# LoRA-conditioned linear folded into top-1 routed low-rank FFN with residual

A Trainium2 kernel in Tile, and a series of changes to it. Each change is traced through the code, then its result is given.

The kernel first folds the weight `w` with the projection `proj` into sixteen 136-column blocks, accumulated by `fold_w` in six PSUM banks, and adds the first batch's adapter product to them. The main loop then runs over 32 token tiles in half steps `n`: `heads` multiplies the transposed `x` by the current batch's matrix `ms`, `route` picks one expert on the vector engine, and `delta` multiplies the routed heads by `fb`. `fold_adapter` builds the matrix of the next batch in two `ps_o` tiles and in columns of four other PSUM banks, alternating between `ms[0]` and `ms[1]`. PSUM passes from the early pools `ps_s` and `ps_h` to two pair pools, each opened by the first `pair_pool(z)` call for it, which closes the older context. Under `tc.manual_schedule()` each engine follows the order of the code, and dependency tracking over the tiles inserts the waits between engines.

## The reference

~~~python
import numpy as np
import jax
import jax.numpy as jnp
def _softmax(x, axis=-1):
    return jax.nn.softmax(x, axis=axis)
def _gelu(x):
    return jax.nn.gelu(x, approximate=True)
def _silu(x):
    return jax.nn.silu(x)
def _sigmoid(x):
    return jax.nn.sigmoid(x)
def _layernorm(x, axis=-1, eps=1e-05):
    m = jnp.mean(x, axis=axis, keepdims=True)
    v = jnp.var(x, axis=axis, keepdims=True)
    return (x - m) / jnp.sqrt(v + eps)
def _scatter_add(tgt, idx, src, axis=0):
    return tgt.at[idx].add(src)
def _segment_sum(src, seg, n):
    return jax.ops.segment_sum(src, seg, n)
kernel_name = 'mk_adaln_ffn_d1_seqx_r2_2e9d1d'
def setup_inputs(seed: int=0):
    np.random.seed(seed)
    _w = jnp.asarray
    def _rec_inputs():
        import jax
        import jax.numpy as jnp
        _rk = jax.random.key(seed)
        x = -0.000125 + 0.9999 * jax.random.normal(jax.random.fold_in(_rk, 1), (8, 512, 2048), jnp.float32)
        _lenS = 512 - jax.random.randint(jax.random.fold_in(_rk, 7), (8,), 0, max(1, 512 // 4) + 1, jnp.int32)
        _lenS2 = 512 - jax.random.randint(jax.random.fold_in(_rk, 8), (8,), 0, max(1, 512 // 4) + 1, jnp.int32)
        itok_B_0_23 = jax.random.randint(jax.random.fold_in(_rk, 11), (8,), 0, 24, jnp.int32)
        return (x, itok_B_0_23)
    x, itok_B_0_23 = _rec_inputs()
    def _L0_cond_setup():
        import jax, jax.numpy as jnp
        import numpy as np
        R = 16
        ALPHA = 32
        SCALING = ALPHA / R
        SLOTS = 32
        IN_F = 2048
        OUT_F = 2048
        B, T = (8, 512)
        key = jax.random.key(seed)
        k1, k2, k3, k4, k5, k6 = jax.random.split(key, 6)
        x = jax.random.normal(k1, (B, T, IN_F), dtype=jnp.float32)
        adapter_mapping = jax.random.randint(k2, (B,), 0, SLOTS, dtype=jnp.int32)
        W = jax.random.normal(k3, (OUT_F, IN_F), dtype=jnp.float32) * 0.02
        b = jax.random.normal(k4, (OUT_F,), dtype=jnp.float32) * 0.02
        lora_As = jax.random.normal(k5, (SLOTS, IN_F, R), dtype=jnp.float32) * 0.02
        lora_Bs = jax.random.normal(k6, (SLOTS, R, OUT_F), dtype=jnp.float32) * 0.02
        return {'x': x, 'adapter_mapping': adapter_mapping, 'W': W, 'b': b, 'lora_As': lora_As, 'lora_Bs': lora_Bs}
    _L0_cond_all = _L0_cond_setup()
    _L0_cond_in = {k: v for k, v in _L0_cond_all.items() if k in ('W', 'b', 'lora_As', 'lora_Bs')}
    del _L0_cond_all
    def _L0_ffn_setup():
        import jax, jax.numpy as jnp
        import numpy as np
        R = 16
        LORA_ALPHA = 16
        SCALING = LORA_ALPHA / R
        key = jax.random.key(seed)
        kx, kr, ka = jax.random.split(key, 3)
        B, S, D, DO, E = (4, 1024, 2048, 2048, 8)
        x = jax.random.normal(kx, (B, S, D), dtype=jnp.float32)
        bound_r = 1.0 / np.sqrt(D)
        route_w = jax.random.uniform(kr, (E, D), jnp.float32, -bound_r, bound_r)
        bound_a = 1.0 / np.sqrt(D)
        A = jax.random.uniform(ka, (E, R, D), jnp.float32, -bound_a, bound_a)
        kb = jax.random.fold_in(key, 7)
        Bw = jax.random.normal(kb, (E, DO, R), dtype=jnp.float32) * 0.02
        return {'x': x, 'route_w': route_w, 'A': A, 'Bw': Bw}
    _L0_ffn_all = _L0_ffn_setup()
    _L0_ffn_in = {k: v for k, v in _L0_ffn_all.items() if k in ('route_w', 'A', 'Bw')}
    del _L0_ffn_all
    return {'x': x, 'itok_B_0_23': itok_B_0_23, 'L0_cond_W': _L0_cond_in['W'], 'L0_cond_b': _L0_cond_in['b'], 'L0_cond_lora_As': _L0_cond_in['lora_As'], 'L0_cond_lora_Bs': _L0_cond_in['lora_Bs'], 'L0_ffn_route_w': _L0_ffn_in['route_w'], 'L0_ffn_A': _L0_ffn_in['A'], 'L0_ffn_Bw': _L0_ffn_in['Bw']}
def reference(x, itok_B_0_23, L0_cond_W, L0_cond_b, L0_cond_lora_As, L0_cond_lora_Bs, L0_ffn_route_w, L0_ffn_A, L0_ffn_Bw):
    import jax
    import jax.numpy as jnp
    def _L0_cond_ref(x, adapter_mapping, W, b, lora_As, lora_Bs):
        import jax, jax.numpy as jnp
        import numpy as np
        R = 16
        ALPHA = 32
        SCALING = ALPHA / R
        SLOTS = 32
        IN_F = 2048
        OUT_F = 2048
        B, T = (8, 512)
        base_out = jnp.einsum('bti,oi->bto', x, W) + b
        A = lora_As[adapter_mapping]
        Bm = lora_Bs[adapter_mapping]
        lora_h = jnp.einsum('bti,bir->btr', x, A)
        lora_out = jnp.einsum('btr,bro->bto', lora_h, Bm)
        return base_out + lora_out * SCALING
    def _L0_ffn_ref(x, route_w, A, Bw):
        import jax, jax.numpy as jnp
        import numpy as np
        R = 16
        LORA_ALPHA = 16
        SCALING = LORA_ALPHA / R
        logits = jnp.einsum('bsd,ed->bse', x, route_w)
        topk_v, topk_idx = jax.lax.top_k(logits, 1)
        E = logits.shape[-1]
        route_weight = jax.nn.one_hot(topk_idx[..., 0], E, dtype=logits.dtype) * topk_v
        h = jnp.einsum('bsd,erd->bser', x, A)
        wh = route_weight[..., None] * h
        out = jnp.einsum('bser,eor->bso', wh, Bw) * SCALING
        return out
    x = x + _L0_ffn_ref(_L0_cond_ref(x, itok_B_0_23, L0_cond_W, L0_cond_b, L0_cond_lora_As, L0_cond_lora_Bs), L0_ffn_route_w, L0_ffn_A, L0_ffn_Bw)
    return x
_drawn_inputs = setup_inputs
def setup_inputs(seed=0):
    import zlib
    import numpy as np
    out = dict(_drawn_inputs(seed))
    spreads = {}
    factors = {'L0_cond_b': 8.0, 'L0_cond_lora_As': 4.418, 'L0_cond_lora_Bs': 4.377}
    for name, (base, spread) in spreads.items():
        noise = np.random.default_rng([zlib.crc32(name.encode()), seed]).standard_normal(out[name].shape)
        drawn = base * np.exp(spread * noise) if base else spread * noise
        out[name] = jnp.asarray(drawn.astype(out[name].dtype))
    for name, factor in factors.items():
        out[name] = (out[name] * factor).astype(out[name].dtype)
    return out
~~~

## The kernel

This version passes the check below.

~~~python
from contextlib import ExitStack
import concourse.bass as bass
import concourse.tile as tile
from concourse import mybir
from concourse.bass import ds, ts
from concourse.masks import make_identity
from concourse._compat import with_exitstack
F32 = mybir.dt.float32
I32 = mybir.dt.int32
ALU = mybir.AluOpType
AX = mybir.AxisListType
COND_SCALING = 2.0
@with_exitstack
def kernel_body(
    ctx: ExitStack,
    tc: tile.TileContext,
    x: bass.AP,
    itok: bass.AP,
    w: bass.AP,
    bias: bass.AP,
    cond_a: bass.AP,
    cond_b: bass.AP,
    proj: bass.AP,
    ffn_b: bass.AP,
    out: bass.AP,
):
    nc = tc.nc
    P = 128
    Q = 32
    NQ = P // Q
    B, T, D = x.shape
    DO = w.shape[0]
    NP = proj.shape[1]
    ER = ffn_b.shape[0]
    E = NP - ER
    R = ER // E
    NJ = D // P
    NO = DO // P
    DQ = D // NQ
    TPB = T // P
    NT = B * TPB
    TPU = 2
    NU = NT // TPU
    XB = 5
    HJ = NJ // 2
    HN = D // 512 // 2
    assert B * R == P and ER == P and DO == D and B == 2 * NQ
    const = ctx.enter_context(tc.tile_pool(name="const", bufs=1))
    xpool = ctx.enter_context(tc.tile_pool(name="xpool", bufs=1))
    qpool = ctx.enter_context(tc.tile_pool(name="qpool", bufs=2))
    tpool = ctx.enter_context(tc.tile_pool(name="tpool", bufs=3))
    small = ctx.enter_context(tc.tile_pool(name="small", bufs=2))
    wctx = ctx.enter_context(ExitStack())
    wpool = wctx.enter_context(tc.tile_pool(name="wpool", bufs=1))
    sctx = ctx.enter_context(ExitStack())
    ps_s = sctx.enter_context(
        tc.tile_pool(name="ps_s", bufs=2, space=bass.MemoryType.PSUM, side="right")
    )
    ps_c = wctx.enter_context(tc.tile_pool(name="ps_c", bufs=1, space=bass.MemoryType.PSUM))
    ctx.enter_context(tc.manual_schedule())
    warm = const.tile([P, P], F32, name="warm")
    nc.vector.memset(warm, 1.0)
    warm_a = const.tile([P, 2], F32, name="warm_a")
    nc.vector.memset(warm_a[:, :1], 1.0)
    it_i = const.tile([P, B], I32, name="it_i")
    pj = wpool.tile([P, NO, NP], F32, name="pj")
    proj_v = proj.rearrange("(c p) e -> p c e", p=P)
    def load_pj(c0, c1, eng=nc.sync):
        eng.dma_start(out=pj[:, c0:c1, :], in_=proj_v[:, c0:c1, :])
    w_tiles = []
    def load_w(oc, parts=1):
        wt = wpool.tile([P, D], F32, tag="w", bufs=6, name=f"w_{oc}")
        for k in range(parts):
            cols = ts(k, D // parts)
            nc.sync.dma_start(out=wt[:, cols], in_=w[ts(oc, P), cols])
        w_tiles.append(wt)
    load_pj(0, 1, nc.scalar)
    load_w(0, 2)
    load_w(1, 2)
    load_pj(3, 5)
    load_w(2)
    load_pj(5, 8)
    load_w(3)
    x_tiles = {}
    xpools = {k: xpool for k in range(3)}
    def load_x(u):
        xt = xpools[u % XB].tile([P, TPU, D], F32, tag=f"x{u % XB}", name=f"x_{u}")
        for k in range(TPU):
            b, r = divmod(TPU * u + k, TPB)
            nc.sync.dma_start(out=xt[:, k, :], in_=x[b, ts(r, P), :])
        x_tiles[u] = xt
    ident = const.tile([P, P], F32, name="ident")
    make_identity(nc, ident)
    nc.scalar.copy(warm_a[:, 1:2], warm_a[:, :1])
    load_pj(1, 2, nc.scalar)
    load_pj(2, 3, nc.scalar)
    ones = nc.const_aps.tensor(1.0, [P, P])
    pm = ps_s.tile([P, P], F32, tag="s", name="pm")
    for _ in range(11):
        nc.tensor.matmul(pm, ones, ones, start=True, stop=True)
    own_i = const.tile([P, B], I32, name="own_i")
    nc.gpsimd.iota(own_i, pattern=[[-R, B]], base=0, channel_multiplier=1)
    rank_i = const.tile([P, E], I32, name="rank_i")
    nc.gpsimd.iota(rank_i, pattern=[[-1, E]], base=E, channel_multiplier=0)
    own = const.tile([P, B], F32, name="own")
    nc.vector.tensor_copy(own, own_i)
    ge0 = const.tile([P, B], F32, name="ge0")
    nc.vector.tensor_scalar(ge0, own, 0.0, None, ALU.is_ge)
    mask = const.tile([P, B], F32, name="mask")
    nc.vector.tensor_scalar(mask, own, float(R - 1), None, ALU.is_le)
    nc.vector.tensor_tensor(mask, mask, ge0, ALU.mult)
    rank = const.tile([P, E], F32, name="rank")
    nc.vector.tensor_copy(rank, rank_i)
    ad_b = tpool.tile([P, NJ, P], F32, tag="t", name="ad_b").rearrange("p j a -> p (j a)")
    ad_ar = qpool.tile([P, 2, D], F32, tag="q", name="ad_ar")[:, 0, :]
    fb = const.tile([P, D], F32, name="fb")
    bias_o = const.tile([P, NO], F32, name="bias_o")
    brow_f = const.tile([P, 1], F32, name="brow_f")
    def load_adapters_b():
        it_f = const.tile([P, B], F32, name="it_f")
        nc.vector.tensor_scalar(it_f, it_i, float(R), None, ALU.mult)
        row_f = const.tile([P, B], F32, name="row_f")
        nc.vector.tensor_tensor(row_f, it_f, own, ALU.add)
        nc.vector.tensor_tensor(row_f, row_f, mask, ALU.mult)
        nc.vector.tensor_reduce(brow_f, row_f, AX.X, ALU.add)
        brow_i = const.tile([P, 1], I32, name="brow_i")
        nc.vector.tensor_copy(brow_i, brow_f)
        nc.gpsimd.indirect_dma_start(
            out=ad_b,
            out_offset=None,
            in_=cond_b,
            in_offset=bass.IndirectOffsetOnAxis(ap=brow_i, axis=0),
        )
    def load_adapters_a():
        arow_i = const.tile([P, 1], I32, name="arow_i")
        nc.vector.tensor_copy(arow_i, brow_f)
        nc.gpsimd.indirect_dma_start(
            out=ad_ar,
            out_offset=None,
            in_=cond_a,
            in_offset=bass.IndirectOffsetOnAxis(ap=arow_i, axis=0),
        )
    half = const.tile([P, 2], F32, name="half")
    def fill_constants():
        nc.vector.tensor_reduce(
            half, mask.rearrange("p (k h) -> p h k", h=2), AX.X, ALU.add
        )
        nc.vector.tensor_scalar(half, half, COND_SCALING, None, ALU.mult)
    JC = NJ * 3 // 4
    parts = (JC, NJ - JC)
    def at(j):
        q, n = divmod(j, NQ)
        return (1, q) if n == 3 else (0, 3 * q + n)
    HQ = NQ // 2
    bank_js = {}
    for q in range(NQ):
        bank_js[q] = [NQ * q + n for n in range(3)]
        if q % HQ == HQ - 1:
            bank_js[NQ + q // HQ] = [NQ * (q - 1) + 3, NQ * q + 3]
    cs = [const.tile([P, n, NP], F32, name=f"c_{n}") for n in parts]
    ms = {0: [const.tile([P, n, NP], F32, name=f"m0_{n}") for n in parts]}
    ad_q = const.tile([P, NQ, 5, P], F32, name="ad_q")
    def spread_a(q, k, copy):
        src = ad_ar[ts(k, Q), :].rearrange("p (j a) -> p j a", a=P)
        dst = ad_q[ts(q, Q), k]
        copy(dst[:, :NQ], src[:, ts(q, NQ)])
        if k == 0 and q % HQ == 0:
            copy(dst[:, NQ:], src[:, ds(NQ * (q + 2) - 1, 1)])
    bq = tpool.tile([P, NQ, DQ], F32, tag="t", name="bq")
    ad_bT = tpool.tile([P, NJ, P], F32, tag="t", name="ad_bT")
    g4 = const.tile([P, B, NP], F32, name="g4")
    c0b = const.tile([P, NP], F32, name="c0b")
    GRP = 512 // NP
    def turn(dst, src, h):
        nc.vector.transpose(
            dst[:, ts(h, HJ), :].rearrange("p j (g t) -> p g j t", t=Q),
            src.rearrange("p g (j a) -> p g j a", a=Q)[:, :, ts(h, HJ), :],
        )
    xq_tiles = {}
    moves = [(g, i) for i in range(NQ) for g in range(NQ)]
    def shuffle(u, ms, copy):
        if not ms:
            return
        if u not in xq_tiles:
            xq_tiles[u] = qpool.tile([P, TPU, NQ, DQ], F32, tag="q", name=f"xq_{u}")
        for g, i in ms:
            src = x_tiles[u][ts(g, Q), :, :].rearrange("p k (j i a) -> p k j i a", i=NQ, a=Q)
            copy(
                xq_tiles[u][ts(i, Q), :, g, :].rearrange("p k (j a) -> p k j a", a=Q),
                src[:, :, :, i, :],
            )
    xT_tiles = {}
    def turn_x(t, h):
        if t >= NT:
            return
        if h == 0:
            xT_tiles[t] = tpool.tile([P, NJ, P], F32, tag="t", name=f"xT_{t}")
        u, k = divmod(t, TPU)
        turn(xT_tiles[t], xq_tiles[u][:, k], h)
    pcs = [ps_c.tile([P, GRP, NP], F32, name=f"pc_{z}") for z in range(len(bank_js))]
    paced = const.tile([P, 2], F32, name="paced")
    def chunk_w(oc):
        nc.scalar.copy(paced[:, :1], w_tiles[oc][:, D - 1 :])
        nc.vector.tensor_copy(paced[:, 1:], w_tiles[oc][:, D - 1 :])
        if oc + 4 < NO:
            if oc in (2, 3):
                load_pj(4 * oc, 4 * oc + 4)
            load_w(oc + 4)
    def place(m, js):
        part, n = at(js[0])
        return m[part][:, ds(n, len(js)), :]
    def fold_w(oc, within=None):
        for k, (z, js) in enumerate(bank_js.items()):
            for n, j in enumerate(js):
                nc.tensor.matmul(
                    pcs[z][:, n, :],
                    w_tiles[oc][:, ts(j, P)],
                    pj[:, oc, :],
                    start=(oc == 0 and n == 0),
                    stop=(oc == NO - 1),
                    skip_group_check=True,
                )
            if oc == NO - 1:
                nc.scalar.copy(place(cs, js), pcs[z][:, : len(js), :])
            if k == 2 and within:
                within()
    bp = wpool.tile([P, NP], F32, name="bp")
    def fold_bias(js):
        for j in js:
            if j == 0:
                nc.vector.tensor_scalar(bp, pj[:, 0, :], bias_o[:, :1], None, ALU.mult)
            else:
                nc.vector.scalar_tensor_tensor(
                    bp, pj[:, j, :], bias_o[:, j : j + 1], bp, ALU.mult, ALU.add
                )
    def spread_b(ms, copy):
        for g, i in ms:
            src = ad_b[ts(g, Q), :].rearrange("p (c i a) -> p c i a", i=NQ, a=Q)
            copy(bq[ts(i, Q), g].rearrange("p (c a) -> p c a", a=Q), src[:, :, i, :])
    def project_bias():
        pb = ps_s.tile([P, NP], F32, tag="s", name="pb")
        nc.tensor.matmul(pb, warm, bp, start=True, stop=True)
        nc.vector.tensor_copy(c0b, pb)
    pg = ps_s.tile([P, NP], F32, tag="s", name="pg")
    def project_adapters():
        for j in range(NO):
            nc.tensor.matmul(
                pg, ad_bT[:, j, :], pj[:, j, :], start=(j == 0), stop=(j == NO - 1)
            )
    def spread_g(ks):
        for k in ks:
            for q in range(NQ):
                nc.vector.tensor_tensor(
                    g4[ts(q, Q), 2 * k : 2 * k + 2, :],
                    pg[ts(k, Q), :].unsqueeze(1).to_broadcast([Q, 2, NP]),
                    half[ts(k, Q), :].unsqueeze(2).to_broadcast([Q, 2, NP]),
                    ALU.mult,
                )
    def adapter_product(b, out, q, n, start=True):
        nc.tensor.matmul(
            out,
            ad_q[ts(q, Q), b // 2, n, :],
            g4[ts(q, Q), b, :],
            start=start,
            stop=True,
            skip_group_check=not start,
            tile_position=(q * Q, 0),
        )
    def first_products():
        for n in range(3):
            for q in range(NQ):
                adapter_product(0, pcs[q][:, n, :], q, n, start=False)
        for n in range(2):
            for k in range(2):
                adapter_product(0, pcs[NQ + k][:, n, :], k * HQ, 3 + n, start=False)
        copies = (nc.vector.tensor_copy, nc.scalar.copy)
        cuts = ((0, 0, 1), (0, 1, 2), *((z, 0, len(bank_js[z])) for z in range(1, NQ + 2)))
        for k, (z, n0, n) in enumerate(cuts):
            js = bank_js[z][n0 : n0 + n]
            copies[k % 2](place(ms[0], js), pcs[z][:, ds(n0, n), :])
    chunk_w(0)
    for oc in range(NO):
        if oc + 1 < NO:
            chunk_w(oc + 1)
        if oc in (12, 13):
            spread_g((2 * (oc - 12), 2 * (oc - 12) + 1))
        fold_w(
            oc,
            project_bias if oc == 13 else None,
        )
        if oc == 1:
            nc.scalar.dma_start(out=it_i, in_=itok.to_broadcast([P, B]))
        if oc == 2:
            fill_constants()
        if oc == 3:
            nc.vector.memset(bias_o, 0.0)
            nc.gpsimd.dma_start(out=bias_o, in_=bias)
        if oc == 4:
            load_adapters_b()
        if oc == 6:
            load_adapters_a()
        if oc == 7:
            fold_bias(range(HJ))
        if oc == 8:
            load_x(0)
            for k in range(NQ):
                for q in range(3):
                    spread_a(q, k, nc.gpsimd.tensor_copy)
            shuffle(0, moves[6:], nc.gpsimd.tensor_copy)
        if oc in (8, 9):
            ms_b = moves[oc % 2 :: 2]
            spread_b(ms_b[:2], nc.scalar.copy)
            spread_b(ms_b[2:], nc.vector.tensor_copy)
        if oc in (10, 11):
            turn(ad_bT, bq, oc - 10)
        if oc == 11:
            for k in range(NQ):
                spread_a(3, k, nc.scalar.copy)
            nc.sync.dma_start(out=fb, in_=ffn_b)
            load_x(1)
            load_x(2)
            fold_bias(range(HJ, NJ))
            project_adapters()
        if oc in (12, 13, 14):
            shuffle(0, moves[2 * (oc - 12) : 2 * (oc - 11)], nc.scalar.copy)
        if oc == 14:
            for h in range(2):
                turn_x(0, h)
    first_products()
    wctx.close()
    ps_o = ctx.enter_context(tc.tile_pool(name="ps_o", bufs=2, space=bass.MemoryType.PSUM))
    hctx = ctx.enter_context(ExitStack())
    ps_h = hctx.enter_context(tc.tile_pool(name="ps_h", bufs=2, space=bass.MemoryType.PSUM))
    xpool2 = ctx.enter_context(tc.tile_pool(name="xpool2", bufs=1))
    ms[1] = [xpool2.tile([P, n, NP], F32, name=f"m1_{n}") for n in parts]
    small2 = ctx.enter_context(tc.tile_pool(name="small2", bufs=2))
    xpools.update({k: xpool2 for k in range(3, XB)})
    ph_tiles = {}
    wh_tiles = {}
    wq_tiles = {}
    pw_tiles = {}
    whT_tiles = {}
    po_tiles = {}
    def batch_of(t):
        return t // TPB
    NS = 6
    pools = {}
    def pair_pool(z):
        if z not in pools:
            (hctx if z else sctx).close()
            pools[z] = ctx.enter_context(
                tc.tile_pool(
                    name=f"ps_2{z}",
                    bufs=1,
                    space=bass.MemoryType.PSUM,
                    side="left" if z else "right",
                    reuse_waits="tile",
                )
            )
        return pools[z].tile([P, TPU, 512], F32, tag=f"h{z}", name=f"ph_{z}")
    def pair_of(t):
        return divmod(t, TPU) if t < NT - 1 else (NU, 0)
    def place_heads(t):
        if t < NS:
            if t not in ph_tiles:
                pool, tag = (ps_h, "h") if t else (ps_s, "s")
                ph_tiles[t] = pool.tile([P, 512], F32, tag=tag, name=f"ph_{t}")
            return ph_tiles[t]
        u, k = pair_of(t)
        if (u,) not in ph_tiles:
            ph_tiles[u,] = pair_pool((u - NS // TPU) % 2)
        return ph_tiles[u,][:, k, :]
    def heads(t, j0, j1):
        m = ms[batch_of(t) % 2]
        ph = place_heads(t)[:, :NP]
        for j in range(j0, j1):
            nc.tensor.matmul(
                ph,
                xT_tiles[t][:, j, :],
                place(m, (j,))[:, 0, :],
                start=(j == 0),
                stop=(j == NJ - 1),
            )
    def route_one(t):
        ph = place_heads(t)[:, :NP]
        nc.vector.tensor_tensor(ph, ph, c0b, ALU.add)
        top = small.tile([P, 1], F32, tag="top", name=f"top_{t}")
        nc.vector.tensor_reduce(top, ph[:, ER:NP], AX.X, ALU.max)
        key = small.tile([P, E], F32, tag="key", name=f"key_{t}")
        nc.vector.scalar_tensor_tensor(key, ph[:, ER:NP], top, rank, ALU.is_equal, ALU.mult)
        win = small.tile([P, 1], F32, tag="win", name=f"win_{t}")
        nc.vector.tensor_reduce(win, key, AX.X, ALU.max)
        rw = small.tile([P, E], F32, tag="rw", name=f"rw_{t}")
        nc.vector.tensor_scalar(rw, key, win, top, ALU.is_equal, ALU.mult)
        wh = small2.tile([P, TPU, ER], F32, tag="wh", name=f"wh_{t}")[:, :1, :]
        nc.vector.tensor_tensor(
            wh[:, 0, :].rearrange("p (e r) -> p e r", r=R),
            ph[:, :ER].rearrange("p (e r) -> p e r", r=R),
            rw.unsqueeze(2).to_broadcast([P, E, R]),
            ALU.mult,
        )
        wh_tiles[t] = wh
    def route(ts_):
        if len(ts_) == 1:
            return route_one(ts_[0])
        n = len(ts_)
        ph = ph_tiles[ts_[0] // TPU,][:, :, :NP]
        nc.vector.tensor_tensor(ph, ph, c0b.unsqueeze(1).to_broadcast([P, n, NP]), ALU.add)
        top, win = [
            small.tile([P, TPU], F32, tag=tag, name=f"{tag}_{ts_[0]}")
            for tag in ("top2", "win2")
        ]
        key = small.tile([P, TPU, E], F32, tag="key2", name=f"key_{ts_[0]}")
        wh = small2.tile([P, TPU, ER], F32, tag="wh", name=f"wh_{ts_[0]}")
        def wide(a):
            return a.unsqueeze(2).to_broadcast([P, n, E])
        nc.vector.tensor_reduce(top, ph[:, :, ER:NP], AX.X, ALU.max)
        nc.vector.tensor_tensor(key, ph[:, :, ER:NP], wide(top), ALU.is_equal)
        nc.vector.tensor_tensor(key, key, rank.unsqueeze(1).to_broadcast([P, n, E]), ALU.mult)
        nc.vector.tensor_reduce(win, key, AX.X, ALU.max)
        nc.vector.tensor_tensor(key, key, wide(win), ALU.is_equal)
        nc.vector.tensor_tensor(key, key, wide(top), ALU.mult)
        nc.vector.tensor_tensor(
            wh.rearrange("p k (e r) -> p k e r", r=R),
            ph[:, :, :ER].rearrange("p k (e r) -> p k e r", r=R),
            key.unsqueeze(3).to_broadcast([P, n, E, R]),
            ALU.mult,
        )
        wh_tiles[ts_[0]] = wh
    def fold_adapter(b, t):
        if t + 1 < NS:
            lasts = [ps_s.tile([P, 512], F32, tag="s", name=f"pa_{b}_{k}") for k in range(2)]
            lasts += [place_heads(t + k) for k in range(2)]
        else:
            lasts = [place_heads(t + k) for k in (-1, 0, 2, 1)]
        lasts = [bank[:, ds(NP + E, NP)] for bank in lasts]
        banks = []
        for k in range(2):
            po = ps_o.tile([P, HN, 512], F32, tag="o", name=f"po_{b}_{k}")
            banks += [
                po[:, n, : GRP * NP].rearrange("p (j e) -> p j e", e=NP) for n in range(HN)
            ]
        for q in reversed(range(NQ)):
            adapter_product(b, lasts[q], q, 3)
        for n in range(3):
            for q in range(NQ):
                adapter_product(b, banks[q][:, n, :], q, n)
        m = ms[b % 2]
        for q in reversed(range(NQ)):
            nc.scalar.copy(m[1][:, q, :], lasts[q])
        for q in range(NQ):
            js = bank_js[q]
            if q < 2:
                nc.vector.tensor_tensor(place(m, js), place(cs, js), banks[q], ALU.add)
            else:
                nc.scalar.copy(place(m, js), banks[q])
    def add_c(b):
        m = ms[b % 2]
        for js in (bank_js[2], bank_js[3]):
            nc.gpsimd.tensor_tensor(place(m, js), place(m, js), place(cs, js), ALU.add)
        nc.gpsimd.tensor_tensor(m[1], m[1], cs[1], ALU.add)
    groups = [(t,) for t in range(NS)]
    groups += [(t, t + 1) for t in range(NS, NT - TPU, TPU)] + [(NT - 2,), (NT - 1,)]
    groups = {g[-1]: g for g in groups}
    def turn_heads(t):
        if t < NS - 1:
            pw = ps_s.tile([P, P], F32, tag="s", name=f"pw_{t}")
        else:
            pw = place_heads(t)[:, ds(NP, P)]
        nc.tensor.transpose(pw, wh_tiles.pop(t)[:, 0, :], ident)
        pw_tiles[t] = pw
    def new_whT(g):
        whT = small2.tile([P, TPU, P], F32, tag="whT", bufs=3, name=f"whT_{g[0]}")
        for k, t in enumerate(g):
            whT_tiles[t] = whT[:, k, :]
        return whT[:, : len(g), :]
    def keep_heads(t):
        nc.scalar.copy(new_whT((t,))[:, 0, :], pw_tiles.pop(t))
    def move_heads(g):
        wh = wh_tiles.pop(g[0])
        wq = small2.tile([P, TPU, P], F32, tag="wq", name=f"wq_{g[0]}")[:, : len(g), :]
        for m, (q, i) in enumerate(moves):
            copy = nc.scalar.copy if m % 2 and m > 2 else nc.gpsimd.tensor_copy
            copy(wq[ts(i, Q), :, ts(q, Q)], wh[ts(q, Q), :, ts(i, Q)])
        wq_tiles[g[0]] = wq
    def turn_moved(g):
        whT = new_whT(g)
        nc.vector.transpose(
            whT.rearrange("p k t -> p (k t)"),
            wq_tiles.pop(g[0]).rearrange("p k a -> p (k a)"),
        )
    ends = {
        (NT - 2, 0): ((1, 512), (0, 512)),
        (NT - 2, 1): (("o", 512), ("o", 512)),
        (NT - 1, 0): ((1, 512), (0, 512)),
        (NT - 1, 1): (("o", 512), ("o", 256), (1, 256)),
    }
    def delta(t, h):
        c0 = h * D // 2
        po_tiles[t, h] = pieces = []
        if (t, h) in ends:
            c = c0
            for tag, n in ends[t, h]:
                pe = (
                    ps_o.tile([P, HN, 512], F32, tag="o", name="pe_o")
                    if tag == "o"
                    else pair_pool(tag)
                )
                pieces.append((ds(c, n), pe[:, 0, :n]))
                c += n
            cuts = pieces
        else:
            po = ps_o.tile([P, HN, 512], F32, tag="o", name=f"po_{t}_{h}")
            cuts = [(ds(c0 + 512 * k, 512), po[:, k, :]) for k in range(HN)]
            pieces.append((ds(c0, D // 2), po.rearrange("p n d -> p (n d)")))
        for cols, part in cuts:
            nc.tensor.matmul(part, whT_tiles[t], fb[:, cols], start=True, stop=True)
    def add_delta(t, h):
        u, k = divmod(t, TPU)
        for m, (cols, part) in enumerate(po_tiles.pop((t, h))):
            xs = x_tiles[u][:, k, cols]
            nc.vector.tensor_tensor(xs, xs, part, ALU.add)
            if (t, h) in ends:
                store(t, cols, nc.scalar if t == NT - 1 and m % 2 else nc.sync)
            elif t >= NT - 4:
                store(t, cols)
            elif h == 1:
                store(t, ds(0, D))
    def store(t, cols, eng=nc.sync):
        u, k = divmod(t, TPU)
        b, r = divmod(t, TPB)
        eng.dma_start(out=out[b, ts(r, P), cols], in_=x_tiles[u][:, k, cols])
    def shuffle_slot(n):
        u, k = divmod(n + 6, 4)
        if 0 < u < NU:
            ms = moves[4 * k : 4 * k + 4]
            na = 3 if k == 2 else 2
            shuffle(u, ms[na:], nc.gpsimd.tensor_copy)
            return u, ms[:na]
        return u, ()
    for u in range(3, XB):
        load_x(u)
    for n in (-2, -1):
        shuffle(*shuffle_slot(n), nc.gpsimd.tensor_copy)
    folds = {8 * b + (3 if b else 5): b + 1 for b in range(B - 1)}.get
    adds_c = {8 * b + (5 if b else 6): b + 1 for b in range(B - 1)}.get
    lags = {5: 4, 11: 6}
    lag, LAG = 3, 6
    due = {}
    done = 0
    for n in range(2 * NT + LAG):
        end = done if folds(n) else max(done, min(n - lag + 1, 2 * NT))
        due[n] = [divmod(p, 2) for p in range(done, end)]
        done = end
        lag = lags.get(n, lag)
    for n in range(2 * NT + LAG + 1):
        t, h = divmod(n, 2)
        if t < NT:
            heads(t, h * HJ, h * HJ + HJ // 2)
            if n == 3:
                turn_heads(0)
            heads(t, h * HJ + HJ // 2, (h + 1) * HJ)
        for p in due.get(n - 1, ())[-1:]:
            add_delta(*p)
        turn_x(t + 1, h)
        if h == 1 and 0 < t < NS:
            keep_heads(t - 1)
        if n == 2 * NS + 3:
            keep_heads(NS - 1)
        if h == 1 and t > NS and t - 1 in groups:
            turn_moved(groups[t - 1])
        if folds(n):
            fold_adapter(folds(n), t)
        if h == 1 and t in groups:
            route(groups[t])
        u, ms_u = shuffle_slot(n)
        shuffle(u, ms_u, nc.gpsimd.tensor_copy if n == 2 else nc.scalar.copy)
        if h == 0 and t > NS and t - 1 in groups:
            move_heads(groups[t - 1])
        if adds_c(n):
            add_c(adds_c(n))
        for p in due.get(n, ())[:-1]:
            delta(*p)
            add_delta(*p)
        for p in due.get(n, ())[-1:]:
            delta(*p)
        if h == 0 and 1 < t < NS:
            turn_heads(t - 1)
        if n == 2 * NS + 1:
            turn_heads(NS - 1)
        for q, r in due.get(n - 2, ()):
            u, k = divmod(q, TPU)
            if r == 1 and k == TPU - 1 and u + XB < NU:
                load_x(u + XB)
def kernel(
    x,
    itok_B_0_23,
    L0_cond_W,
    L0_cond_b,
    L0_cond_lora_As,
    L0_cond_lora_Bs,
    L0_ffn_route_w,
    L0_ffn_A,
    L0_ffn_Bw,
):
    import numpy as np
    import concourse.bacc as bacc
    from concourse.bass_utils import run_bass_kernel_spmd
    slots, d, r = L0_cond_lora_As.shape
    e, do, _ = L0_ffn_Bw.shape
    laid = {
        "x": np.asarray(x),
        "itok": np.asarray(itok_B_0_23).reshape(1, -1),
        "w": np.asarray(L0_cond_W),
        "bias": np.asarray(L0_cond_b).reshape(-1, 128).T,
        "cond_a": np.asarray(L0_cond_lora_As).transpose(0, 2, 1).reshape(slots * r, d),
        "cond_b": np.asarray(L0_cond_lora_Bs).reshape(slots * r, -1),
        "proj": np.concatenate(
            [np.asarray(L0_ffn_A).reshape(e * r, -1), np.asarray(L0_ffn_route_w)]
        ).T,
        "ffn_b": np.asarray(L0_ffn_Bw).transpose(0, 2, 1).reshape(e * r, do),
    }
    nc = bacc.Bacc("TRN2", target_bir_lowering=False, num_devices=1)
    arrays, args = {}, []
    for name, a in laid.items():
        a = np.ascontiguousarray(a)
        arrays[f"in_{name}_dram"] = a
        args.append(
            nc.dram_tensor(
                f"in_{name}_dram", a.shape, mybir.dt.from_np(a.dtype), kind="ExternalInput"
            ).ap()
        )
    args.append(nc.dram_tensor("out_0_dram", x.shape, F32, kind="ExternalOutput").ap())
    with tile.TileContext(nc) as tc:
        kernel_body(tc, *args)
    res = run_bass_kernel_spmd(nc, [arrays], core_ids=[0])
    return res.results[0]["out_0_dram"]
~~~

## The check

Each version is built for the chip and then run in the instruction-level simulator with its race detector on. The run must end, and the outputs must be finite and agree with the reference within bounds. A version can fail by a data race (a PSUM bank conflict among them), a semaphore race, a deadlock, NaN or inf, wrong values, a read of memory that it has not written, or a refusal by the build. The simulator fills memory that was never written with NaN and refuses most reads of bytes that still belong to an earlier tile. Tile gives a tile its slot at its first write; tiles of one tag take their slots in the order in which the code first writes them, while other ready work may be reordered; a deadlock over slots is found when the kernel is built.

## Change 1, to the kernel above

~~~diff
--- before.py
+++ after.py
@@ -74,8 +74,10 @@
             cols = ts(k, D // parts)
             nc.sync.dma_start(out=wt[:, cols], in_=w[ts(oc, P), cols])
         w_tiles.append(wt)
-    load_pj(0, 1, nc.scalar)
+    load_pj(0, 1)
     load_w(0, 2)
+    load_pj(1, 2, nc.scalar)
+    load_pj(2, 3, nc.scalar)
     load_w(1, 2)
     load_pj(3, 5)
     load_w(2)
@@ -563,10 +565,8 @@
         for p in due.get(n - 1, ())[-1:]:
             add_delta(*p)
         turn_x(t + 1, h)
-        if h == 1 and 0 < t < NS:
+        if h == 1 and 0 < t <= NS:
             keep_heads(t - 1)
-        if n == 2 * NS + 3:
-            keep_heads(NS - 1)
         if h == 1 and t > NS and t - 1 in groups:
             turn_moved(groups[t - 1])
         if folds(n):
@@ -584,10 +584,8 @@
             add_delta(*p)
         for p in due.get(n, ())[-1:]:
             delta(*p)
-        if h == 0 and 1 < t < NS:
+        if h == 0 and 1 < t <= NS:
             turn_heads(t - 1)
-        if n == 2 * NS + 1:
-            turn_heads(NS - 1)
         for q, r in due.get(n - 2, ()):
             u, k = divmod(q, TPU)
             if r == 1 and k == TPU - 1 and u + XB < NU:
~~~

The change issues early loads of `pj` slices 0 to 2 among the first `load_w` calls, and moves `turn_heads(NS - 1)` and `keep_heads(NS - 1)` into the general conditions. Two things are to be checked: whether `fold_w` reads `pj[:, 1:3]` properly ordered against both loads of it, and whether the columns `pw_tiles[5]` takes in `ph_5` are free of `fold_adapter`'s `lasts` by then.

Slices 1 and 2 of `pj` are now loaded twice on the scalar queue: between `load_w(0, 2)` and `load_w(1, 2)`, and again after the `warm_a` copy. Both loads fetch the same part of `proj_v`, and both precede `chunk_w(0)` and every `fold_w` in the code. Access tracking makes the second write wait for the first, and the matmuls of `fold_w(1)` and `fold_w(2)` wait for the second. `load_pj(0, 1)` heads the sync queue with nothing ahead of it. The reads are ordered after both loads.

`fold_adapter(2, 5)` runs at `n` = 11 and puts `lasts[1]` in columns 144 to 279 of `ph_5`. The scalar copy of `lasts[1]` into `m[1]` and then `route((5,))` are emitted in the same step. `turn_heads(5)` now runs at `n` = 12 and writes columns 136 to 263, after those tracked reads; `keep_heads(5)` follows at `n` = 13. `delta(5, 0)` first needs `whT_5` at `n` = 16, and `pair_pool(1)` closes `hctx` at `n` = 16 too. The columns are free in time.

Verdict: it passes the check.

Result: the version passed the check.

## Change 2, on top of change 1

~~~diff
--- before.py
+++ after.py
@@ -94,8 +94,6 @@
     ident = const.tile([P, P], F32, name="ident")
     make_identity(nc, ident)
     nc.scalar.copy(warm_a[:, 1:2], warm_a[:, :1])
-    load_pj(1, 2, nc.scalar)
-    load_pj(2, 3, nc.scalar)
     ones = nc.const_aps.tensor(1.0, [P, P])
     pm = ps_s.tile([P, P], F32, tag="s", name="pm")
     for _ in range(11):
@@ -345,7 +343,7 @@
     po_tiles = {}
     def batch_of(t):
         return t // TPB
-    NS = 6
+    NS = 8
     pools = {}
     def pair_pool(z):
         if z not in pools:
@@ -370,7 +368,7 @@
             return ph_tiles[t]
         u, k = pair_of(t)
         if (u,) not in ph_tiles:
-            ph_tiles[u,] = pair_pool((u - NS // TPU) % 2)
+            ph_tiles[u,] = pair_pool(u % 2)
         return ph_tiles[u,][:, k, :]
     def heads(t, j0, j1):
         m = ms[batch_of(t) % 2]
@@ -430,7 +428,7 @@
         )
         wh_tiles[ts_[0]] = wh
     def fold_adapter(b, t):
-        if t + 1 < NS:
+        if t < NS:
             lasts = [ps_s.tile([P, 512], F32, tag="s", name=f"pa_{b}_{k}") for k in range(2)]
             lasts += [place_heads(t + k) for k in range(2)]
         else:
@@ -546,7 +544,6 @@
         shuffle(*shuffle_slot(n), nc.gpsimd.tensor_copy)
     folds = {8 * b + (3 if b else 5): b + 1 for b in range(B - 1)}.get
     adds_c = {8 * b + (5 if b else 6): b + 1 for b in range(B - 1)}.get
-    lags = {5: 4, 11: 6}
     lag, LAG = 3, 6
     due = {}
     done = 0
@@ -554,7 +551,8 @@
         end = done if folds(n) else max(done, min(n - lag + 1, 2 * NT))
         due[n] = [divmod(p, 2) for p in range(done, end)]
         done = end
-        lag = lags.get(n, lag)
+        if folds(n):
+            lag = min(lag + 1, LAG)
     for n in range(2 * NT + LAG + 1):
         t, h = divmod(n, 2)
         if t < NT:
~~~

The change drops the later loads of `pj` slices 1 and 2, raises `NS` to 8, picks pair pools by `u % 2`, and steps `lag` at each fold. Two things are to be checked: whether every `ps_s` tile, `pa_2_0` and `pa_2_1` included, is finished when `pair_pool(0)` closes `sctx`, and whether each `whT` is kept before the `delta` that the new `lag` schedules.

With `NS` = 8, the first pair tile is asked for by `heads(8)` at `n` = 16, where `u` = 4 gives `pair_pool(0)`. Before that, `fold_adapter(2, 5)` at `n` = 11 meets `t < NS` and puts `pa_2_0` and `pa_2_1` in `ps_s`; `keep_heads(4)` in that step has already read `pw_4`, and the scalar copies of `lasts` read both `pa` tiles. The last `ps_s` tile is `pw_6`, written at `n` = 14 and kept at `n` = 15. All accesses precede the close of `sctx`. `pw_7` lies in `ph_7`, is kept at `n` = 17, and `pair_pool(1)` comes at `n` = 19.

`lag` becomes 4 after `n` = 5, 5 after 11 and 6 after 19. `keep_heads(t)` runs at `n` = 2t + 3. The first deltas of tiles 0 to 7 fall at 3, 6, 8, 10, 13, 15, 17 and 20, against keeps at 3, 5, 7, 9, 11, 13, 15 and 17; at `n` = 3 the keep comes first in the body. Pair (8, 9) is turned at 21 and used at 22. Slices 1 and 2 of `pj` keep their early loads.

Verdict: it passes the check.

Result: the version passed the check.

## Change 3, on top of change 1

~~~diff
--- before.py
+++ after.py
@@ -74,10 +74,8 @@
             cols = ts(k, D // parts)
             nc.sync.dma_start(out=wt[:, cols], in_=w[ts(oc, P), cols])
         w_tiles.append(wt)
-    load_pj(0, 1)
+    load_pj(0, 1, nc.scalar)
     load_w(0, 2)
-    load_pj(1, 2, nc.scalar)
-    load_pj(2, 3, nc.scalar)
     load_w(1, 2)
     load_pj(3, 5)
     load_w(2)
@@ -370,7 +368,7 @@
             return ph_tiles[t]
         u, k = pair_of(t)
         if (u,) not in ph_tiles:
-            ph_tiles[u,] = pair_pool((u - NS // TPU) % 2)
+            ph_tiles[u,] = pair_pool(u % 2)
         return ph_tiles[u,][:, k, :]
     def heads(t, j0, j1):
         m = ms[batch_of(t) % 2]
~~~

The change restores the initial `pj` and `w` load order and selects the pair pool by `u % 2` while `NS` stays 6. Two things are to be checked: whether `pj[:, 1:3]` is still loaded before `fold_w` reads it, and whether all uses of `ph_4` and `ph_5` are over when the first `pair_pool` call closes the context that holds their pool.

`load_pj(1, 2, nc.scalar)` and `load_pj(2, 3, nc.scalar)` still follow the `warm_a` copy, ahead of `chunk_w(0)`. Nothing before them on the scalar queue waits for a fold, so `fold_w(1)` and `fold_w(2)` find their slices loaded.

At `n` = 11, `fold_adapter(2, 5)` has `t + 1` = 6, so `lasts` is `place_heads` of 4, 5, 7 and 6. `ph_4` and `ph_5` hold the two banks of `ps_h`. For tile 7, `u` = 3 and `u % 2` = 1, so `pair_pool(1)` closes `hctx`. Of eight banks, `ps_o` has four and the open `ps_s` two; the new two-bank tile lands on those of `ph_4` and `ph_5` and needs both released.

Its first write is the product for `q` = 3, first in `reversed(range(NQ))`. The release of `ph_5` and `ph_4` needs the products for `q` = 1 and 0, and later `turn_heads(5)`. Those stand behind `q` = 3 on the tensor queue, and the Trainium skill's page "TensorE: Matmul & The Clock Gate" says matmuls start in program order. The head product waits for products that wait behind it.

Verdict: it deadlocks.

Result: the version deadlocked.

~~~text
DeadlockException: Deadlock detected!
  line 630, in kernel: with tile.TileContext(nc) as tc:
~~~

## Change 4, on top of change 2

~~~diff
--- before.py
+++ after.py
@@ -184,11 +184,7 @@
         if u not in xq_tiles:
             xq_tiles[u] = qpool.tile([P, TPU, NQ, DQ], F32, tag="q", name=f"xq_{u}")
         for g, i in ms:
-            src = x_tiles[u][ts(g, Q), :, :].rearrange("p k (j i a) -> p k j i a", i=NQ, a=Q)
-            copy(
-                xq_tiles[u][ts(i, Q), :, g, :].rearrange("p k (j a) -> p k j a", a=Q),
-                src[:, :, :, i, :],
-            )
+            copy(xq_tiles[u][ts(i, Q), :, g, :], x_tiles[u][ts(g, Q), :, ts(i, DQ)])
     xT_tiles = {}
     def turn_x(t, h):
         if t >= NT:
~~~

The change makes `shuffle` copy a contiguous block of `DQ` columns per move instead of gathering every fourth group of `Q` columns. Two things are to be checked: whether the sixteen `moves` still write every element of `xq_tiles[u]` that `turn_x` reads, and whether the `x` feature that `turn` puts at each partition and block `j` of `xT_tiles` matches the feature in `place(m, (j,))`.

`moves` holds all sixteen pairs of `g` and `i`. Each move writes partitions 32i to 32i + 31 of `xq_tiles[u]`, both `k`, group `g` and all 512 columns. Together they cover 128 partitions, 2 tiles, 4 groups and 512 columns. `turn_x` reads no unwritten element, and each source block of `DQ` columns lies inside `x`.

In the version it starts from, column 32j + a of `xq` at partition block i held feature 128j + 32i + a. Now it holds feature 512i + 32j + a. `turn` is unchanged: it moves column 32j + a of block i to partition 32i + a of block `j` in `xT_tiles`. `fold_w` still builds block `j` from `w_tiles[oc][:, ts(j, P)]`, so `place(m, (j,))` has feature 128j + 32i + a at that partition.

The two agree only where 480i = 96j, that is `j` = 5i. That is 4 of the 64 combinations of `i` and `j`. In the other 60, `heads` multiplies an `x` feature by another feature's row, so the heads and the expert choice are wrong, and the added deltas with them.

Verdict: it gives wrong values.

Result: the version gave wrong values.

~~~text
output 0 (8, 512, 2048): relative error 5.014e-01 (under 2e-2 is asked for); farthest at (5, 304, 131): -4.594231605529785 for 1.4574568271636963
~~~

## Change 5, to the kernel above

~~~diff
--- before.py
+++ after.py
@@ -273,11 +273,11 @@
         for n in range(2):
             for k in range(2):
                 adapter_product(0, pcs[NQ + k][:, n, :], k * HQ, 3 + n, start=False)
-        copies = (nc.vector.tensor_copy, nc.scalar.copy)
-        cuts = ((0, 0, 1), (0, 1, 2), *((z, 0, len(bank_js[z])) for z in range(1, NQ + 2)))
-        for k, (z, n0, n) in enumerate(cuts):
-            js = bank_js[z][n0 : n0 + n]
-            copies[k % 2](place(ms[0], js), pcs[z][:, ds(n0, n), :])
+        for z in range(NQ + 2):
+            js = bank_js[z]
+            (nc.scalar.copy if z % 2 else nc.vector.tensor_copy)(
+                place(ms[0], js), pcs[z][:, : len(js), :]
+            )
     chunk_w(0)
     for oc in range(NO):
         if oc + 1 < NO:
@@ -343,7 +343,7 @@
     po_tiles = {}
     def batch_of(t):
         return t // TPB
-    NS = 6
+    NS = 8
     pools = {}
     def pair_pool(z):
         if z not in pools:
~~~

The change copies each `pcs` bank in `first_products` whole, alternating engines by bank, and raises `NS` from 6 to 8. Two things are to be checked: whether the per-bank copies put every block of `ms[0]` in the position `heads` reads, and whether `turn_heads(7)` and `keep_heads(7)` finish with `ph_7` before `fold_adapter` has `pair_pool(1)` close `hctx`.

Banks 0 to 3 hold blocks 4q, 4q + 1 and 4q + 2; bank 4 holds 3 and 7, bank 5 holds 11 and 15. `at(4q)` is part 0, position 3q, so three blocks go to positions 3q to 3q + 2. `at(3)` is part 1, position 0, and `at(11)` part 1, position 2, so two blocks go to 0 and 1, or to 2 and 3. These are the positions `place(m, (j,))` gives `heads`. The six copies cover 12 + 4 blocks, and each bank is read by one engine after its products.

With `NS` = 8, `turn_heads(7)` runs at `n` = 17 and `keep_heads(7)` at `n` = 19. The fold for batch 3 is also at `n` = 19, where `place_heads(11)` has `u` = 5 and calls `pair_pool(1)`. In the loop body `if n == 2 * NS + 3` stands before `fold_adapter`, so the last access to `ph_7` is emitted before `hctx` closes; it waits on tensor work of `n` = 17 and, for the slot of `whT_4`, on that of `n` = 15, none of it later. `delta(7, 0)` comes at `n` = 20. `sctx` closes at `n` = 16, after `keep_heads(6)` at 15.

Verdict: it passes the check.

Result: the version passed the check.
